# A change to a kernel

A Trainium2 kernel in Tile. Each change is traced through the code before it is run; then its result is given, and at the end why.

## The inputs

From the reference program:

~~~python
kernel_name = 'mk_adaln_ffn_d1_seqx_r2_fff9f0'
~~~

The reference program's inputs, by name, type and shape:

~~~text
x: float32 [4, 1024, 512]
cond_256: float32 [4, 128]
L0_cond_q_right: float32 [4, 128]
L0_cond_spectral_gate: float32 [1, 1, 1, 128]
L0_ffn_gate_w: float32 [8, 512]
L0_ffn_fc1_w: float32 [8, 2048, 512]
L0_ffn_fc1_b: float32 [8, 1, 2048]
L0_ffn_fc2_w: float32 [8, 2048, 512]
L0_ffn_fc2_b: float32 [8, 1, 512]
~~~

## The kernel

This version passes the check below. Parts that the changes do not touch are left out, as marked.

~~~python
from contextlib import ExitStack
import concourse.bass as bass
import concourse.tile as tile
from concourse import mybir
from concourse.ap import dram_disjoint_views
from concourse.masks import make_identity, make_upper_triangular
from concourse._compat import with_exitstack
F32 = mybir.dt.float32
BF16 = mybir.dt.bfloat16
F16 = mybir.dt.float16
I32 = mybir.dt.int32
AF = mybir.ActivationFunctionType
ALU = mybir.AluOpType
AX = mybir.AxisListType
PSUM = bass.MemoryType.PSUM
P = 128
D = 512
NJ = 4
E = 8
K = 2
H = 2048
N = 4096
NT = N // P
CAP = K * (N // E)
NS = E * CAP // P
HALF = 512
PER = HALF // P
NG = 4
HG = H // NG
HB = HG // 2
NHC = H // P
DB = D // 2
EPS = 1e-8
CW = 32
QT = P // CW
SIGN_L = ((1, -1, -1, -1), (1, 1, -1, 1), (1, 1, 1, -1), (1, -1, 1, 1))
SIGN_R = ((1, 1, 1, 1), (-1, 1, -1, 1), (-1, 1, 1, -1), (-1, -1, 1, 1))
# ... lines 38 to 50 left out
):
    nc = tc.nc
    V = nc.vector
    const = ctx.enter_context(tc.tile_pool(name="const", bufs=1))
    wpool = ctx.enter_context(tc.tile_pool(name="wpool", bufs=2))
    wsum = ctx.enter_context(tc.tile_pool(name="wsum", bufs=1))
    dram = ctx.enter_context(tc.tile_pool(name="dram", bufs=1, space=bass.MemoryType.DRAM))
    choice = dram.tile([N, 4], F32, name="choice")
    q_sb = const.tile([P, 33 + NJ * E], F32, name="q_sb")
    gw_sb = q_sb[:, 33:].rearrange("p (i e) -> p i e", e=E)
    b1_sb = const.tile([P, E, NHC], F32, name="b1_sb")
    nc.sync.dma_start(q_sb, small)
    nc.scalar.dma_start(b1_sb, b1)
    ident = const.tile([P, P], F32, name="ident")
    picked = const.tile([P, NT, 4], F32, name="picked")
    M = const.tile([P, NJ, NJ], F32, name="M")
    slot_tok = const.tile([P, NS], I32, name="slot_tok")
    slot_add = const.tile([P, NS], I32, name="slot_add")
    slot_cho = const.tile([P, NS], I32, name="slot_cho")
    def load_w1(k):
        e, g = divmod(k, NG)
        w = wpool.tile([P, 2, 2, 2, HB], F32, tag="w1", name=f"w1_{k}")
        nc.sync.dma_start(w, w1[e, g])
        return w
    def load_w2(k):
        e, g = divmod(k, NG)
        w = wpool.tile([P, 2, 2, D], F32, tag="w2", name=f"w2_{k}")
        nc.sync.dma_start(
            w, w2[e, g * HG : (g + 1) * HG, :].rearrange("(a c p) d -> p a c d", p=P, c=2)
        )
        return w
    def sums(pool, tag, k, shape, b11, b12, b21, b22, minus=False):
        t = [pool.tile(shape, F32, tag=f"{tag}{i}", name=f"{tag}{i}_{k}") for i in range(4)]
        G = nc.gpsimd
        steps = [
            lambda: G.tensor_tensor(t[0], b12, b11, ALU.subtract),
            lambda: G.tensor_tensor(t[1], b22, t[0], ALU.subtract),
            lambda: G.tensor_tensor(t[2], *((b12, b22) if minus else (b22, b12)), ALU.subtract),
            lambda: G.tensor_tensor(t[3], b21, t[1], ALU.subtract),
        ]
        return [b11, b21, b22, t[3], t[0], t[1], t[2]], steps
    def left1(k, w):
        s = [wsum.tile([P, 2, HB], F32, tag=f"s{i}", name=f"s{i}_{k}") for i in range(4)]
        G = nc.gpsimd
        steps = [
            lambda: G.tensor_tensor(s[0], w[:, 1, 0], w[:, 1, 1], ALU.add),
            lambda: G.tensor_tensor(s[1], s[0], w[:, 0, 0], ALU.subtract),
            lambda: G.tensor_tensor(s[2], w[:, 0, 0], w[:, 1, 0], ALU.subtract),
            lambda: G.tensor_tensor(s[3], w[:, 0, 1], s[1], ALU.subtract),
        ]
        return [w[:, 0, 0], w[:, 0, 1], s[3], w[:, 1, 1], s[0], s[1], s[2]], steps
    HS = HALF // 2
    def left_sub(k, n, block, tag=None):
        G = nc.gpsimd
        t = wsum.tile([P, 4, P], F32, tag=f"sub{tag or n}", name=f"sub{n}_{k}")
        def b(m, c):
            return block[:, c, m * P : (m + 1) * P]
        steps = [
            lambda: G.tensor_tensor(t[:, 0], b(1, 0), b(1, 1), ALU.add),
            lambda: G.tensor_tensor(t[:, 1], t[:, 0], b(0, 0), ALU.subtract),
            lambda: G.tensor_tensor(t[:, 2], b(0, 0), b(1, 0), ALU.subtract),
            lambda: G.tensor_tensor(t[:, 3], b(0, 1), t[:, 1], ALU.subtract),
        ]
        return [b(0, 0), b(0, 1), t[:, 3], b(1, 1), t[:, 0], t[:, 1], t[:, 2]], steps
    def right_sub(pool, e, n, block):
        t = pool.tile([P, 4, HS], F32, tag=f"xsub{n}", name=f"xsub{n}_{e}")
        def b(c, h):
            return block[:, c, h * HS : (h + 1) * HS]
        steps = [
            lambda: V.tensor_tensor(t[:, 0], b(0, 1), b(0, 0), ALU.subtract),
            lambda: V.tensor_tensor(t[:, 1], b(1, 1), t[:, 0], ALU.subtract),
            lambda: V.tensor_tensor(t[:, 2], b(1, 1), b(0, 1), ALU.subtract),
            lambda: V.tensor_tensor(t[:, 3], b(1, 0), t[:, 1], ALU.subtract),
        ]
        return [b(0, 0), b(1, 0), b(1, 1), t[:, 3], t[:, 0], t[:, 1], t[:, 2]], steps
    def right2(k, w):
        return sums(
            wsum,
            "t",
            k,
            [P, 2, DB],
            w[:, 0, :, :DB],
            w[:, 0, :, DB:],
            w[:, 1, :, :DB],
            w[:, 1, :, DB:],
            minus=True,
        )
    KE = K * E
    TG = 16
    GROUPS = NT // TG
    TC = 8
    BIG = 1.5 * 2.0**23
    PT = CAP // P
    WIDE = 40.0
    with ExitStack() as rctx:
        rctx.enter_context(tc.manual_schedule())
        rp = rctx.enter_context(tc.tile_pool(name="rp", bufs=1))
        xp = rctx.enter_context(tc.tile_pool(name="xp", bufs=GROUPS * NJ))
        gp = rctx.enter_context(tc.tile_pool(name="gp", bufs=2))
        oh = rctx.enter_context(tc.tile_pool(name="oh", bufs=2))
        rps = rctx.enter_context(tc.tile_pool(name="rps", bufs=2, space=PSUM))
        tps = rctx.enter_context(tc.tile_pool(name="tps", bufs=1, space=PSUM))
        def bank(pool, tag, n=""):
            return pool.tile([P, 512], F32, tag=tag, name=f"{tag}{n}")
        xb = {}
        for g in range(GROUPS):
            for j in range(NJ):
                xb[g, j] = xp.tile([P, QT, TG * CW], F32, tag="xb", name=f"xb{g}_{j}")
                nc.sync.dma_start(xb[g, j], xt[g, j])
        w1_next, w2_next = load_w1(0), load_w2(0)
        sign = rp.tile([P, 2, NJ, NJ], F32, name="sign")
# ... lines 162 to 167 left out
        eps = rp.tile([P, 1], F32, name="eps")
        V.memset(eps, EPS)
        PK = 2
        Gw = rp.tile([P, PK, NJ, CW], F32, name="Gw")
        V.memset(Gw, 0.0)
        make_identity(nc, ident)
        upper = rp.tile([P, P], BF16, name="upper")
        make_upper_triangular(nc, upper, 1.0, diag=False)
        ones = rp.tile([P, P], BF16, name="ones")
        nc.gpsimd.memset(ones, 1.0)
        def iota(shape, pattern, base, mult, name):
            i = rp.tile(shape, I32, name=name + "_i")
            nc.gpsimd.iota(i, pattern=pattern, base=base, channel_multiplier=mult)
            return i
        MID = N // 2
        TILES = [P, E, PT]
# ... lines 184 to 195 left out
        SUM = 4
        PAD = TG - SUM
        cnt = [
            [rp.tile([P, PAD + TG + 1, KE], BF16, name=f"cnt{g}_{i}") for i in range(3)]
# ... lines 200 to 205 left out
        ss = rp.tile([P, 2], F32, name="ss")
        sq = rp.tile([P, 2, NJ], F32, name="sq")
        for s in range(2):
            nc.scalar.activation(sq[:, s], q4[:, s, 0, :], AF.Square, accum_out=ss[:, s : s + 1])
        rt = rp.tile([P, 2], F32, name="rt")
        nc.scalar.activation(rt, ss, AF.Sqrt, bias=eps)
        LR = rp.tile([P, 2, NJ, NJ], F32, name="LR")
        V.tensor_tensor(LR, q4, sign, ALU.mult)
        CUBE = [P, NJ, NJ, NJ]
        prod = rp.tile(CUBE, F32, name="prod")
# ... lines 216 to 222 left out
        GC = [P, NJ, E, NJ]
        gprod = rp.tile(GC, F32, name="gprod")
# ... lines 225 to 230 left out
        G = rp.tile([P, NJ, E], F32, name="G")
        V.tensor_reduce(G, gprod, AX.X, ALU.add)
        rr = rp.tile([P, 2], F32, name="rr")
        V.reciprocal(rr, rt)
        rt2 = rp.tile([P, 2], F32, name="rt2")
# ... lines 236 to 238 left out
        norm = rp.tile([P, 1], F32, name="norm")
# ... lines 240 to 243 left out
        rev = rp.tile([P, E], F32, name="rev")
        V.tensor_copy(rev, rev_i)
        mid = (P - 1) / 2
        lane = rp.tile([P, P, TC, K], F16, name="lane")
        tile_no = rp.tile([P, E, PT, TC, K], F16, name="tile_no")
        for k in range(K):
            lane_f = rp.tile([P, P], F32, name=f"lane_f{k}")
# ... lines 251 to 258 left out
            tile_f = rp.tile(TILES, F32, name=f"tile_f{k}")
# ... lines 260 to 266 left out
        tok_f = rp.tile([P, NT], F32, name="tok_f")
        V.tensor_copy(tok_f, tok_i)
        tok_no = rp.tile([P, NT, K], F16, name="tok_no")
        V.tensor_copy(tok_no, tok_f.unsqueeze(2).to_broadcast([P, NT, K]))
        place = rp.tile([P, PT], F32, name="place")
# ... lines 272 to 275 left out
        second = rp.tile([P, NT], F32, name="second")
        rank_first = rp.tile([P, NT, K], F32, name="rank_first")
        tok_ps = bank(tps, "tok_ps")[:, : K * NS].rearrange("p (k s) -> p k s", k=K)
        BK = TG // PK
# ... lines 280 to 293 left out
        def turned(g):
            t = gp.tile([P, BK, CW], F32, tag="lt", name=f"lts{g}")
            V.transpose(t.rearrange("p t w -> p (t w)"), lt_ps[g])
            lg[g] = t[:, :, : PK * E].rearrange("p b (s e) -> p s b e", s=PK)
        def choose(g):
            ts = slice(g * TG, (g + 1) * TG)
            mask = cnt[g][0][:, PAD : PAD + TG].rearrange("p t (k e) -> p t k e", k=K)
            def over_e(a):
                return a.unsqueeze(2).to_broadcast(T8)
            mx = gp.tile([P, TG], F32, tag="mx", name=f"mx{g}")
            V.tensor_reduce(mx.rearrange("p (s b) -> p s b", s=PK), lg[g], AX.X, ALU.max)
            d = gp.tile(T8, F32, tag="d", name=f"d{g}")
# ... lines 306 to 313 left out
            ex = gp.tile(T8, F32, tag="ex", name=f"ex{g}")
            nc.scalar.activation(ex, d, AF.Exp)
            q = gp.tile(T8, F32, tag="q", name=f"q{g}")
            V.scalar_tensor_tensor(q, d, 0.0, revb, ALU.is_equal, ALU.mult)
            for k in range(K):
# ... lines 319 to 321 left out
                if k == 0:
                    V.scalar_tensor_tensor(ex, mask[:, :, 0, :], -2.0, ex, ALU.mult, ALU.add)
                    V.tensor_reduce(second[:, ts], ex, AX.X, ALU.max)
                    q = gp.tile(T8, F32, tag="q", name=f"q1{g}")
# ... lines 326 to 352 left out
        def places(g):
            each = [P, TG, K]
            r = gp.tile([P, TG, KE], F32, tag="r", name=f"r{g}")
# ... lines 356 to 358 left out
            loc = gp.tile(each, F32, tag="loc", name=f"loc{g}")
            V.tensor_reduce(loc, r.rearrange("p t (k e) -> p t k e", k=K), AX.X, ALU.add)
            h = gp.tile(each, F32, tag="h", name=f"h{g}")
            V.tensor_scalar(h, loc, 1.0 / P, BIG, ALU.mult, ALU.add)
            V.tensor_scalar(h, h, BIG, None, ALU.subtract)
            lo = gp.tile(each, F16, tag="lo", name=f"lo{g}")
            hi = gp.tile(each, F16, tag="hi", name=f"hi{g}")
# ... lines 366 to 370 left out
        A, W = {}, {}
        def one_hots(g, c, hi, lo, parts=1, by_tile=True):
            hi, lo = (
                a[:, c * TC : (c + 1) * TC].rearrange("p t k -> p (t k)") for a in (hi, lo)
            )
            tok = tok_no[:, g * TG + c * TC : g * TG + (c + 1) * TC].rearrange("p t k -> p (t k)")
            of_tile = [P, NS, TC * K]
            B = oh.tile(of_tile, F16, tag="B", name=f"B{g}_{c}")
            W[g, c] = oh.tile(of_tile, F16, tag="W", name=f"W{g}_{c}")
            A[g, c] = oh.tile([P, P, TC * K], F16, tag="A", name=f"A{g}_{c}")
            V.tensor_tensor(B, tile_no, hi.unsqueeze(1).to_broadcast(of_tile), ALU.is_equal)
            if by_tile:
                for t in range(TC):
# ... lines 384 to 387 left out
                    )
            else:
                V.tensor_tensor(W[g, c], B, tok.unsqueeze(1).to_broadcast(of_tile), ALU.mult)
            n = TC * K // parts
            for i in range(parts):
                part = slice(i * n, (i + 1) * n)
                V.tensor_tensor(
                    A[g, c][:, :, part],
                    lane[:, :, part],
                    lo[:, part].unsqueeze(1).to_broadcast([P, P, n]),
                    ALU.is_equal,
                )
        def tokens(g, c):
            for t in range(TC):
                for k in range(K):
                    nc.tensor.matmul(
                        tok_ps[:, k, :],
                        lhsT=A[g, c][:, :, t * K + k],
                        rhs=W[g, c][:, :, t * K + k],
                        start=g == 0 and c == 0 and t == 0 and k == 0,
                        stop=g == GROUPS - 1 and c == TG // TC - 1 and t == TC - 1,
                        skip_group_check=True,
                    )
        last = GROUPS - 1
# ... lines 412 to 426 left out
        total = rp.tile([P, KE], F32, name="total")
# ... lines 428 to 431 left out
        SE = [P, E, PT]
        placed = place.unsqueeze(1).to_broadcast(SE)
        left = [rp.tile(SE, F32, name=f"left{k}") for k in range(K)]
        has = rp.tile([P, K, E, PT], F32, name="has")
        any_ = rp.tile(SE, F32, name="any")
        has0 = has[:, 0]
        def of_e(k):
            return total[:, k * E : (k + 1) * E].unsqueeze(2).to_broadcast(SE)
        Q = nc.gpsimd
        Q.tensor_tensor(left[0], of_e(0), placed, ALU.subtract)
        Q.tensor_scalar(has0, left[0], 0.5, None, ALU.is_ge)
        Q.tensor_scalar(has[:, 1], has0, -1.0, 1.0, ALU.mult, ALU.add)
# ... lines 444 to 453 left out
        tok = rp.tile([P, K, NS], F32, name="tok")
        V.tensor_tensor(tok, tok_ps, has.rearrange("p k e s -> p k (e s)"), ALU.mult)
        tokf = rp.tile([P, NS], F32, name="tokf")
# ... lines 457 to 459 left out
        den = rp.tile([P, NT], F32, name="den")
# ... lines 461 to 464 left out
        t = rp.tile([P, NS], F32, name="t")
        V.tensor_scalar(t, tokf, -(P - 1) / 2, 1.0 / P, ALU.add, ALU.mult)
        V.tensor_scalar(t, t, BIG, None, ALU.add)
        V.tensor_scalar(t, t, BIG, None, ALU.subtract)
        u = rp.tile([P, NS], F32, name="u")
        V.scalar_tensor_tensor(u, t, -float(P), tokf, ALU.mult, ALU.add)
        V.scalar_tensor_tensor(u, u, float(NT), t, ALU.mult, ALU.add)
        V.tensor_copy(slot_cho, u)
    hp = ctx.enter_context(tc.tile_pool(name="hp", bufs=1))
    xdp = ctx.enter_context(tc.tile_pool(name="xdp", bufs=2))
    xtp = ctx.enter_context(tc.tile_pool(name="xtp", bufs=1))
    xgp = ctx.enter_context(tc.tile_pool(name="xgp", bufs=1))
    op = ctx.enter_context(tc.tile_pool(name="op", bufs=1))
    ap = ctx.enter_context(tc.tile_pool(name="ap", bufs=1))
    sp = ctx.enter_context(tc.tile_pool(name="sp", bufs=2))
    ps_x = ctx.enter_context(tc.tile_pool(name="ps_x", bufs=1, space=PSUM))
    ps_1 = ctx.enter_context(tc.tile_pool(name="ps_1", bufs=4, space=PSUM))
    ps_2 = ctx.enter_context(tc.tile_pool(name="ps_2", bufs=3, space=PSUM))
    SLOTS = CAP // P
    LEFT, RIGHT = slice(0, DB), slice(DB, D)
    STORED = (0, 1, 4, 5, 2, 3, 6, 7)
    NK = E * NG
    LAG = 2
    slots_of = [xgp.tile([P, PER, D], F32, name=f"rows{half}") for half in range(2)]
    def gather(e, st, src, at):
        t = slots_of[at // PER][:, at % PER]
        s = e * SLOTS + st
        nc.gpsimd.indirect_dma_start(
            out=t,
            out_offset=None,
            in_=src,
            in_offset=bass.IndirectOffsetOnAxis(ap=slot_tok[:, s : s + 1], axis=0),
        )
        return t
    def bank1(name):
        return ps_1.tile([P, HALF], F32, tag="p1", name=name)
    beside = [hp.tile([P, 4, 2, HALF], F32, name=f"beside{i}") for i in range(2)]
    unused = [hp.tile([P, 2, HALF], F32, name=f"hidden{i}") for i in range(3)]
    stored, turned_of = {}, {}
    out_of = dram_disjoint_views(out, SLOTS)
    class Rows:
        def __init__(self, e):
            self.e = e
            self.c = sp.tile([P, SLOTS, 4], F32, tag="c", name=f"c_{e}")
            self.w = sp.tile([P, SLOTS], F32, tag="w", name=f"w_{e}")
            self.rows = [None] * SLOTS
        def gather_choice(self, st):
            s = self.e * SLOTS + st
            nc.gpsimd.indirect_dma_start(
                out=self.c[:, st, :],
                out_offset=None,
                in_=choice,
                in_offset=bass.IndirectOffsetOnAxis(ap=slot_cho[:, s : s + 1], axis=0),
            )
        def gather_rows(self, st):
            assert self.e == E - 1 or STORED.index(st) in turned_of[self.e + 1]
            self.rows[st] = gather(self.e, st, out, STORED.index(st))
        def weights(self):
            mine = sp.tile([P, SLOTS, K], F32, tag="mine", name=f"mine_{self.e}")
            V.tensor_scalar(mine, self.c[:, :, K:], float(E - self.e), None, ALU.is_equal)
            V.tensor_tensor(mine, mine, self.c[:, :, :K], ALU.mult)
            V.tensor_reduce(self.w, mine, AX.X, ALU.add)
        def weigh(self, st, acc, columns=slice(0, D)):
            r = self.rows[st][:, columns]
            V.scalar_tensor_tensor(r, acc, self.w[:, st : st + 1], r, ALU.mult, ALU.add)
        def scatter(self, st):
            s = self.e * SLOTS + st
            stored.setdefault(self.e, set()).add(st)
            nc.gpsimd.indirect_dma_start(
                out=out_of[st],
                out_offset=bass.IndirectOffsetOnAxis(ap=slot_add[:, s : s + 1], axis=0),
                in_=self.rows[st],
                in_offset=None,
                bounds_check=N - 1,
                oob_is_err=False,
            )
        def store(self, st, acc):
            if self.e == E - 1:
                self.weigh(st, acc)
                self.scatter(st)
                return
            nc.scalar.activation(acc, acc, AF.Copy, scale=self.w[:, st : st + 1])
            r = self.rows[st]
            nc.gpsimd.tensor_tensor(r, acc, r, ALU.add)
            self.scatter(st)
    class Slots:
        def __init__(self, e):
            self.e = e
            self.a = xdp.tile([P, NJ, HALF], F32, tag="xa", name=f"xa_{e}")
            self.c = xtp.tile([P, 2, HALF], F32, tag="xc", name=f"xc_{e}")
            self.b = xdp.tile([P, 2, HALF], F32, tag="xb", name=f"xb_{e}")
            self.rotated = 0
        def gather(self, half):
            for st in range(half * PER, (half + 1) * PER):
                gather(self.e, st, x, st)
        def gather_ahead(self, t, half, st):
            s = self.e * SLOTS + half * PER + st
            nc.gpsimd.indirect_dma_start(
                out=t,
                out_offset=None,
                in_=xq,
                in_offset=bass.IndirectOffsetOnAxis(ap=slot_tok[:, s : s + 1], axis=0),
            )
        def exchange(self, t, half, at, b):
            assert self.e == 1 or all(
                STORED[half * PER + st] in stored[self.e - 2] for st in range(at, at + t.shape[1])
            )
            for q in range(QT):
                nc.sync.dma_start(
                    slots_of[half][
                        q * CW : (q + 1) * CW, at : at + t.shape[1], b * P : (b + 1) * P
                    ],
                    t[b * CW : (b + 1) * CW, :, q * P : (q + 1) * P],
                )
        def arrive(self, half, part):
            n = PER if half == 0 else 2
            t = self.a if half == 0 else self.b
            at = part // 2 * n
            if part % 2 == 0:
                return [
                    lambda st=st: self.gather_ahead(t[:, st], half, at + st) for st in range(n)
                ]
            return [lambda b=b: self.exchange(t, half, at, b) for b in range(QT)]
        def turn_squares(self, half, j, t):
            V.transpose(
                t.rearrange("p (a w) -> p a w", w=CW),
                slots_of[half].rearrange("p s (q j w) -> p j (s q) w", q=QT, j=NJ)[:, j],
            )
            if j == NJ - 1:
                for st in range(PER):
                    turned_of.setdefault(self.e, set()).add(half * PER + st)
        def steps(self, half):
            bank = {}
            def squares(j):
                bank[j] = self.bank(half, j, ps_x, "xps")
                self.turn_squares(half, j, bank[j])
            for j in range(NJ):
                yield lambda j=j: squares(j)
                if j == 0:
                    yield lambda: [self.add(half, i, 0, bank[0]) for i in range(2)]
                    yield lambda: [self.add(half, i, 0, bank[0]) for i in range(2, NJ)]
                    continue
                for i in range(NJ):
                    yield lambda i=i, j=j: self.add(half, i, j, bank[j])
        def of(self, half, i):
            return self.a[:, i] if half == 0 else (self.c[:, i] if i < 2 else self.b[:, i - 2])
        def bank(self, half, j, pool, tag):
            return pool.tile([P, HALF], F32, tag=tag, name=f"xps_{self.e}_{half}_{j}")
        def transpose(self, half, j, st, t):
            nc.tensor.transpose(
                t[:, st * P : (st + 1) * P], slots_of[half][:, st, j * P : (j + 1) * P], ident
            )
        def add(self, half, i, j, t):
            self.rotated += i == NJ - 1
            self.weighted(self.of(half, i), i, j, t)
        def weighted(self, to, i, j, t):
            if j == 0:
                nc.scalar.activation(to, t, AF.Copy, scale=M[:, i, 0:1])
            else:
                V.scalar_tensor_tensor(to, t, M[:, i, j : j + 1], to, ALU.mult, ALU.add)
        def factors(self):
            return sums(
                xtp,
                "x",
                self.e,
                [P, 2, HALF],
                self.a[:, :2],
                self.c,
                self.a[:, 2:],
                self.b,
            )
    now = [0, 0]
    background = []
    fetches = []
    def turn(n=1):
        for _ in range(n):
            if background:
                background.pop(0)()
        if fetches:
            fetches.pop(0)()
    def product2(out, st0, factors, n, first, tiles=range(2)):
        for m in tiles:
            for c in range(2):
                nc.tensor.matmul(
                    out[m] if isinstance(out, list) else out[:, m],
                    lhsT=factors[0][n][:, c, (st0 + m) * P : (st0 + m + 1) * P],
                    rhs=factors[1][n][:, c, :],
                    start=first and c == 0 and (m == 0 or isinstance(out, list)),
                    stop=c == 1,
                    skip_group_check=True,
                )
        if st0 + 2 == PER and 1 in tiles and n in (2, 4, 5):
            unused.append(factors[0][n])
            if n == 2 and waiting:
                background.insert(0, waiting.pop())
    waiting = []
    def chain(k):
        h11, h22, h21, r12 = (beside[k % 2][:, i] for i in range(4))
        s1, s2 = unused.pop(0), unused.pop(0)
        hidden[k] = [h11, h21, None, h22, s1, s2, r12]
        def last():
            hidden[k][2] = s4 = unused.pop(0)
            V.tensor_tensor(s4, h21, s2, ALU.subtract)
        background[:0] = [
            lambda: V.scalar_tensor_tensor(s1, r12, 0.0, h22, ALU.max, ALU.add),
            lambda: V.tensor_tensor(s2, s1, h11, ALU.subtract),
            lambda: V.scalar_tensor_tensor(r12, r12, 0.0, h11, ALU.max, ALU.subtract),
        ]
        (waiting if k else background).append(last)
    hidden = {}
    def relu(h):
        nc.scalar.activation(h, h, AF.Relu)
    def within(out, subs, n, i, first=False):
        nc.tensor.matmul(
            out,
            lhsT=subs[0][n][i],
            rhs=subs[1][n][i],
            start=first,
            stop=True,
            skip_group_check=True,
        )
    def layer1(k, factors, subs):
        e, g = divmod(k, NG)
        lo, hi = (b1_sb[:, e, g * 4 + 2 * a : g * 4 + 2 * a + 2] for a in range(2))
        h = beside[k % 2]
        h11, h22, h21, r12 = (h[:, i] for i in range(4))
        A, B = slice(0, HS), slice(HS, HALF)
        a = [bank1(f"a{m}_{k}") for m in range(2)]
        def half(out, m, n, first):
            for c in range(2):
                nc.tensor.matmul(
                    out,
                    lhsT=factors[0][n][:, c, m * P : (m + 1) * P],
                    rhs=factors[1][n][:, c, :],
                    start=first and c == 0,
                    stop=c == 1,
                    skip_group_check=True,
                )
        for m in range(2):
            half(a[m], m, 0, True)
            nc.scalar.activation(h11[:, m], a[m], AF.Identity, bias=lo[:, m : m + 1])
            if m == 1:
                nc.scalar.activation(r12[:, m], a[m], AF.Identity, bias=lo[:, m : m + 1])
                nc.scalar.activation(h21[:, m], a[m], AF.Identity, bias=hi[:, m : m + 1])
            yield
        def singles(bank, n, first=False):
            within(bank[:, A], subs, n, 1, first)
            within(bank[:, B], subs, n, 2)
        def both(bank, n, o, i, first=False):
            within(bank[:, A], subs, n, i, first)
            within(bank[:, B], subs, o, i)
        def add(two, m, half, bank):
            to = two[:, :, m, half]
            V.tensor_tensor(to, bank.rearrange("p (n s) -> p n s", n=2), to, ALU.add)
        def add_twice(two, bank):
            to = two[:, :, :, B]
            term = bank.rearrange("p (n s) -> p n s", n=2).unsqueeze(2).to_broadcast([P, 2, 2, HS])
            V.tensor_tensor(to, term, to, ALU.add)
        def add_to_both(two, m, half, term):
            to = two[:, :, m, half]
            V.tensor_tensor(to, term.unsqueeze(1).to_broadcast([P, 2, HS]), to, ALU.add)
        def add_twice_to_both(two, term):
            to = two[:, :, :, B]
            term = term.unsqueeze(1).unsqueeze(1).to_broadcast([P, 2, 2, HS])
            V.tensor_tensor(to, term, to, ALU.add)
        def add_pair(one, bank):
            V.tensor_tensor(one[:, 0], bank, one[:, 0], ALU.add)
        two, three = h[:, 0:3:2], h[:, 2:4]
        t5 = bank1(f"t5_{k}")
        singles(a[0], 5)
        nc.scalar.activation(r12[:, 0], a[0], AF.Identity, bias=lo[:, 0:1])
        within(t5[:, A], subs, 5, 0, True)
        yield
        singles(a[0], 6)
        nc.scalar.activation(h21[:, 0], a[0], AF.Identity, bias=hi[:, 0:1])
        within(t5[:, B], subs, 5, 4)
        add_to_both(three, 0, A, t5[:, A])
        yield
        t, u = bank1(f"t1_{k}"), bank1(f"u1_{k}")
        within(t5[:, A], subs, 5, 5)
        add_to_both(three, 0, B, t5[:, A])
        add_twice_to_both(three, t5[:, B])
        both(t, 1, 6, 0, True)
        add(two, 0, A, t)
        yield
        within(t5[:, A], subs, 5, 6)
        add_to_both(three, 1, B, t5[:, A])
        both(t, 1, 6, 5)
        add(two, 0, B, t)
        both(u, 1, 6, 4, True)
        add_twice(two, u)
        yield
        within(t5[:, A], subs, 5, 3)
        add_to_both(three, 1, A, t5[:, A])
        both(t, 1, 6, 6)
        add(two, 1, B, t)
        singles(u, 1, True)
        add_pair(h11, u)
        yield
        both(t, 1, 6, 3)
        add(two, 1, A, t)
        relu(h11)
        yield
        nc.scalar.activation(h22[:, 1], h21[:, 1], AF.Copy)
        two = h[:, 1:4:2]
        b, t4 = bank1(f"b_{k}"), bank1(f"t4_{k}")
        singles(b, 4, True)
        V.tensor_tensor(h22[:, 0], b, h21[:, 0], ALU.add)
        within(t4[:, A], subs, 4, 0, True)
        add_to_both(two, 0, A, t4[:, A])
        yield
        within(t4[:, A], subs, 4, 5)
        within(t4[:, B], subs, 4, 4)
        add_to_both(two, 0, B, t4[:, A])
        add_twice_to_both(two, t4[:, B])
        yield
        t, u = bank1(f"t3_{k}"), bank1(f"u3_{k}")
        singles(b, 2)
        within(t4[:, A], subs, 4, 6)
        add_to_both(two, 1, B, t4[:, A])
        both(t, 3, 2, 0, True)
        add_pair(r12, b)
        add(three, 0, A, t)
        yield
        within(t4[:, A], subs, 4, 3)
        add_to_both(two, 1, A, t4[:, A])
        relu(h22)
        both(t, 3, 2, 5)
        add(three, 0, B, t)
        both(u, 3, 2, 4, True)
        add_twice(three, u)
        yield
        both(t, 3, 2, 6)
        add(three, 1, B, t)
        singles(u, 3, True)
        add_pair(h21, u)
        yield
        both(t, 3, 2, 3)
        add(three, 1, A, t)
        relu(h21)
        chain(k)
        yield
    PAIRS = (slice(0, 2 * P), slice(2 * P, 4 * P))
    def layer1_plain(k, w, x):
        e, g = divmod(k, NG)
        lo, hi = (b1_sb[:, e, g * 4 + 2 * a : g * 4 + 2 * a + 2] for a in range(2))
        h11, h22, h21, r12 = (beside[k % 2][:, i] for i in range(4))
        for half in range(2):
            to = ((h11, lo, AF.Relu), (h21, hi, AF.Relu)) if half == 0 else (
                (h22, hi, AF.Relu), (r12, lo, AF.Identity))
            blocks = (0, 1) if half == 0 else (1, 0)
            ps = [[bank1(f"p{half}{n}{m}_{k}") for m in range(2)] for n in range(2)]
            read = None
            parts = PAIRS if half == 0 else (slice(0, HALF),)
            for at, i in ((at, i) for at in parts for i in range(NJ)):
                done = i == NJ - 1 and at.stop == HALF
                for n, block in enumerate(blocks):
                    for m in range(2):
                        nc.tensor.matmul(
                            ps[n][m][:, at],
                            lhsT=w[:, block, i // 2, i % 2, m * P : (m + 1) * P],
                            rhs=x.of(half, i)[:, at],
                            start=i == 0 and at.start == 0,
                            stop=i == NJ - 1,
                            skip_group_check=True,
                        )
                        if read:
                            read()
                            read = None
                        if done:
                            h, bias, func = to[n]
                            read = lambda h=h[:, m], ps=ps[n][m], func=func, b=bias[:, m : m + 1]: (
                                nc.scalar.activation(h, ps, func, bias=b)
                            )
                if done:
                    read()
                if half == 1 and done:
                    chain(k)
                if len(parts) == 1 or i % 2:
                    yield
    def first_layers():
        xs = Slots(0)
# ... lines 847 to 849 left out
        def banks(half):
            return [xs.bank(half, j, *((ps_x, "xps") if j == 3 else (ps_2, "p2"))) for j in range(NJ)]
        def rotated(half):
            t = banks(half)
            for st in range(PER):
                for j in range(NJ):
                    xs.transpose(half, j, st, t[j])
            for i in range(NJ):
                for j in range(NJ):
                    xs.add(half, i, j, t[j])
# ... lines 860 to 877 left out
        xf, fill = xs.factors()
        left_f, w1_t = None, None
        w1_of = {}
        lefts, right_subs = {}, {}
        TURN_OF_SUM = {8: 2, 11: 0, 12: 1, 13: 3}
        nxt = None
        ARRIVE = (
# ... lines 885 to 901 left out
        for k in range(NK):
            e, g = divmod(k, NG)
            if k + 1 < NK:
                w1_t = load_w1(k + 1)
                if k == 0:
                    loaded[1] = load_w2(1)
                w1_of[k + 1] = w1_t
                left_n, steps = left1(k + 1, w1_t)
            else:
                left_n, steps = None, []
            if g == 0 and e + 1 < E:
                nxt = Slots(e + 1)
            fill_n = []
            if g == NG - 1 and e + 1 < E:
                xf_n, fill_n = nxt.factors()
            if k == 0:
                rights[0], more = right2(0, w2_next)
                lefts[1], first_sub = left_sub(1, 1, w1_t[:, 0, 1])
                lefts[6], second_sub = left_sub(1, 6, left_n[6])
                for f in [*more, *steps, *first_sub, *second_sub]:
                    f()
            ahead = {i: [] for i in range(14)}
            def later(steps, turns):
                for f, i in zip(steps, turns):
                    ahead[i].append(f)
            if k:
                lefts[5], more = left_sub(k, 5, left_f[5], 4)
                later(more, (0, 0, 1, 1))
                for n, block, turns in (
                    (2, left_f[2], (2, 3, 4, 4)),
                    (3, w1_of[k][:, 1, 1], (4, 5, 5, 6)),
                ):
                    lefts[n], more = left_sub(k, n, block)
                    later(more, turns)
                if k == 1 or g == 0:
                    for n, turns in (
                        (5, (1, 2, 3, 4)),
                        (6, (2, 3, 4, 5)),
                        (4, (5, 6, 7, 9)),
                        (2, (6, 7, 10, 11)),
                        (3, (7, 10, 11, 12)),
                    ):
                        right_subs[n], more = right_sub(xtp, e, n, xf[n])
                        later(more, turns)
                if k == 1:
                    right_subs[1], more = right_sub(xtp, e, 1, xf[1])
                    later(more, (0, 0, 1, 1))
                its = dict(lefts)
                units = layer1(k, (left_f, xf), (its, right_subs))
            else:
                units = layer1_plain(k, w1_next, xs)
            for i, _ in enumerate(units):
                now[:] = k, i
                if k > 1 and i == 3:
                    loaded[k] = load_w2(k)
                if k:
                    if i == 8 and k + 1 < NK:
                        for n, block, turns in (
                            (1, w1_of[k + 1][:, 0, 1], (8, 8, 9, 9)),
                            (6, left_n[6], (9, 10, 10, 11)),
                        ):
                            lefts[n], more = left_sub(k + 1, n, block)
                            later(more, turns)
                        if g == NG - 1:
                            right_subs[1], more = right_sub(xtp, e + 1, 1, xf_n[1])
                            later(more, (10, 12, 12, 13))
                    if i == 6:
                        its[4], more = left_sub(k, 4, left_f[4])
                        later(more, (6, 6, 7, 7))
                    for f in ahead[i]:
                        f()
                if k == 0 and i == 2:
                    rotated(1)
                    for f in fill:
                        f()
                if k == 0 and i == 1:
                    nc.scalar.dma_start(choice.rearrange("(p t) c -> p t c", p=P), picked)
                    nc.scalar.dma_start(*(a.rearrange("(b r) d -> r b d", r=PT) for a in (out, x)))
                if e + 1 < E:
                    for part in ARRIVE[e > 0].get((g, i), ()):
                        fetches.extend(nxt.arrive(*part))
                    if (g, i) in (((1, 7), (2, 6)) if e else ((1, 11), (2, 6))):
                        background.extend(nxt.steps(g - 1))
                if k and left_n and i in TURN_OF_SUM:
                    steps[TURN_OF_SUM[i]]()
                if k and fill_n and i >= 10:
                    assert nxt.rotated == 2 * NJ
                    fill_n.pop(0)()
                yield
            left_f = left_n
            if g == NG - 1 and e + 1 < E:
                xf = xf_n
    loaded = {}
    rights = {}
    biases = {}
    def load_b2(e):
        b2_sb = op.tile([P, D], F32, tag="b2", name=f"b2_{e}")
        nc.gpsimd.dma_start(b2_sb, b2[e : e + 1, :].to_broadcast([P, D]))
        biases[e] = b2_sb.unsqueeze(1).to_broadcast([P, 4, D])
    def second_layers():
        accs, rows = {}, {}
        def banks(name, separate):
            if separate:
                return [bank1(f"{name}_{m}")[:, :DB] for m in range(2)]
            return ps_2.tile([P, 2, DB], F32, tag="p2", name=name)
        def add(to, a, b):
            if isinstance(a, list):
                for m in range(2):
                    V.tensor_tensor(to[:, m], a[m], b[:, m], ALU.add)
            else:
                V.tensor_tensor(to, a, b, ALU.add)
        def start(k, st0):
            e, g = divmod(k, NG)
            if g == 0:
                before = biases[e]
                accs[st0] = ap.tile([P, 4, D], F32, tag=f"acc{st0}", name=f"acc{st0}_{e}")
            else:
                before = accs[st0]
            a = banks(f"a2_{k}_{st0}", (k, st0) == units[-1])
            v1 = accs[st0][:, :2, :DB]
            product2(a, st0, (hidden[k], rights[k]), 0, True)
            add(v1, a, before[:, :2, :DB])
            return a, v1
        units = [(k, st0) for k in range(NK) for st0 in range(0, PER, 2)]
        a, v1 = start(0, 0)
        yield
        for n, (k, st0) in enumerate(units):
            e, g = divmod(k, NG)
            acc = accs[st0]
            before = biases[e] if g == 0 else acc
            factors = (hidden[k], rights[k])
            if g == 2 and st0 == 0:
                r = rows[e] = Rows(e)
                fetches.extend(lambda st=st, r=r: r.gather_choice(st) for st in range(SLOTS))
            if g == (NG - 1 if e + 1 < E else 2) and st0 == 0:
                fetches.extend(lambda st=st, r=rows[e]: r.gather_rows(st) for st in STORED)
            if g == NG - 1 and st0 == 0:
                background.append(rows[e].weights)
                if e + 1 < E:
# ... lines 1041 to 1045 left out
            b = ps_2.tile([P, 2, DB], F32, tag="p2", name=f"b2_{k}_{st0}")
            product2(b, st0, factors, 1, True)
            V.tensor_tensor(o11, b, v1, ALU.add)
            yield
            product2(a, st0, factors, 5, False)
            add(o12, a, i12)
            yield
            tiles = STORED[2 * st0 : 2 * st0 + 4]
            last = n + 1 == len(units)
            if last:
                while background or fetches:
                    turn()
                r = rows[e]
                for m in range(2):
                    r.weigh(tiles[m], o11[:, m], LEFT)
                    r.weigh(tiles[m], o12[:, m], RIGHT)
                    r.weigh(tiles[2 + m], i21[:, m], LEFT)
                b = banks("b_last", True)
                product2(b, st0, factors, 4, True)
                add(o22, b, i22)
                product2(a, st0, factors, 6, False)
# ... lines 1067 to 1077 left out
                return
            product2(b, st0, factors, 4, True)
            yield
            product2(a, st0, factors, 6, False)
            V.tensor_tensor(o22, a, i22, ALU.add)
            V.tensor_tensor(o22, b, o22, ALU.add)
            yield
            last_of_group = st0 + 2 == PER
            if last_of_group and k + 1 < NK:
                rights[k + 1], more = right2(k + 1, loaded[k + 1])
            ahead = start(*units[n + 1])
            yield
            product2(a, st0, factors, 3, False)
            V.tensor_tensor(o21, a, i21, ALU.add)
            if last_of_group and k + 1 < NK:
                for f in more[:3]:
                    f()
            yield
            product2(b, st0, factors, 2, False)
            V.tensor_tensor(o12, b, o12, ALU.add)
            if last_of_group and k + 1 < NK:
                more[3]()
            if g == NG - 1:
                for i, st in enumerate(tiles):
                    background.append(
                        lambda st=st, r=rows[e], a=acc[:, i, :]: r.store(st, a)
                    )
            yield
            a, v1 = ahead
    PACE = (
        [(1, 1)] * 2 + [(1, 1)] * 4 + [(0, 0)] + [(0, 1)] * 5 + [(1, 1), (0, 0)],
        [(1, 1)] * 4 + [(1, 2), (0, 2), (0, 0), (0, 1), (0, 1), (0, 0), (1, 1), (0, 0), (1, 1), (0, 0)],
        [(1, 1)] * 2 + [(2, 1)] * 2 + [(1, 2), (1, 1), (0, 0), (0, 1), (0, 1), (0, 0), (1, 1), (0, 0), (1, 1), (0, 0)],
        [(1, 1)] * 6 + [(0, 0)] + [(0, 1)] * 4 + [(1, 2), (1, 2), (1, 1)],
    )
    with tc.manual_schedule():
        first, second = first_layers(), second_layers()
        for _ in range(2 * NJ + LAG):
            next(first)
            turn()
        going = True
        while going:
            going = False
            for n, gen in enumerate((first, second)):
                if next(gen, "end") != "end":
                    going = True
                k, i = now
                turn(1 if k in (0, NK - 1) else PACE[3 if k == 1 else min(k % NG, 2)][i][n])
        while background:
            turn()
def kernel(**inputs):
    import numpy as np
    import concourse.bacc as bacc
    from concourse.bass_utils import run_bass_kernel_spmd
    a = {k: np.asarray(v) for k, v in inputs.items()}
    x = np.ascontiguousarray(a["x"]).reshape(N, D)
    cross = [i ^ k for i in range(NJ) for k in range(NJ)]
    small = np.concatenate(
        [
            a["cond_256"].T[:, cross],
            a["L0_cond_q_right"].T[:, cross],
            a["L0_cond_spectral_gate"].reshape(1, P).T,
            a["L0_ffn_gate_w"].reshape(E, NJ, P).transpose(2, 1, 0).reshape(P, NJ * E),
        ],
        axis=1,
    )
    laid = {
        "x": x,
        "xq": x.reshape(N, NJ, 4, 32).transpose(0, 2, 1, 3).reshape(N, D),
        "xt": x.reshape(2, 16, 4, 32, NJ, P).transpose(0, 4, 5, 2, 1, 3),
        "small": small,
        "b1": a["L0_ffn_fc1_b"].reshape(E, NHC, P).transpose(2, 0, 1),
        "w1": a["L0_ffn_fc1_w"].reshape(E, NG, 2, HB, 2, 2, P).transpose(0, 1, 6, 2, 4, 5, 3),
        "w2": a["L0_ffn_fc2_w"],
        "b2": a["L0_ffn_fc2_b"].reshape(E, D),
    }
    nc = bacc.Bacc("TRN2", target_bir_lowering=False, num_devices=1)
    arrays, args = {}, []
    for name, v in laid.items():
        v = np.ascontiguousarray(v)
        arrays[f"in_{name}_dram"] = v
        args.append(
            nc.dram_tensor(
                f"in_{name}_dram", v.shape, mybir.dt.from_np(v.dtype), kind="ExternalInput"
            ).ap()
        )
    args.append(nc.dram_tensor("out_0_dram", (N, D), F32, kind="ExternalOutput").ap())
    with tile.TileContext(nc) as tc:
        kernel_body(tc, *args)
    r = run_bass_kernel_spmd(nc, [arrays], core_ids=[0])
    return r.results[0]["out_0_dram"].reshape(4, 1024, D)
~~~

## The check

Each version is built for the chip and then run in the instruction-level simulator with its race detector on. The run must end, and the outputs must be finite and agree with the reference within bounds. A version can fail by a data race, a semaphore race, a deadlock, NaN or inf, wrong values, a read of memory that it has not written, or a refusal by the build. The simulator fills memory that was never written with NaN and refuses most reads of bytes that still belong to an earlier tile. Tile gives a tile its slot at its first write; tiles of one tag take their slots in the order in which the code first writes them, while other ready work may be reordered; a deadlock over slots is found when the kernel is built. The race detector takes semaphore waits and drains, with what follows from them, as order. Queue order serves between TensorE's matmuls and transposes, except in the row-tile case below; on another engine it does not order a compute instruction's write after an earlier compute instruction's read, whatever the distance. It also counts as data races, when nothing orders them, two engines on one PSUM bank and 32-partition quadrant, reads included; two matmuls from different row tiles of one tiling mode into one bank and quadrant; and two Pool instructions in which different Q7 cores both read or both write the same 16 partitions, the cores being counted from each operand's start partition. A wait on an engine's compute instruction covers its earlier compute instructions. Most reads of SBUF or PSUM bytes last written under another tensor's name are refused, padding included.

## Change 1, to the kernel above

~~~diff
--- before.py
+++ after.py
@@ -499,6 +499,9 @@
     def bank1(name):
         return ps_1.tile([P, HALF], F32, tag="p1", name=name)
     beside = [hp.tile([P, 4, 2, HALF], F32, name=f"beside{i}") for i in range(2)]
+    b1_over = const.tile([P, E, NG, 2], F32, name="b1_over")
+    by_half = b1_sb.rearrange("p e (g a m) -> p e g a m", a=2, m=2)
+    nc.gpsimd.tensor_tensor(b1_over, by_half[:, :, :, 1], by_half[:, :, :, 0], ALU.subtract)
     unused = [hp.tile([P, 2, HALF], F32, name=f"hidden{i}") for i in range(3)]
     stored, turned_of = {}, {}
     out_of = dram_disjoint_views(out, SLOTS)
@@ -686,6 +689,7 @@
     def layer1(k, factors, subs):
         e, g = divmod(k, NG)
         lo, hi = (b1_sb[:, e, g * 4 + 2 * a : g * 4 + 2 * a + 2] for a in range(2))
+        over = b1_over[:, e, g]
         h = beside[k % 2]
         h11, h22, h21, r12 = (h[:, i] for i in range(4))
         A, B = slice(0, HS), slice(HS, HALF)
@@ -705,7 +709,6 @@
             nc.scalar.activation(h11[:, m], a[m], AF.Identity, bias=lo[:, m : m + 1])
             if m == 1:
                 nc.scalar.activation(r12[:, m], a[m], AF.Identity, bias=lo[:, m : m + 1])
-                nc.scalar.activation(h21[:, m], a[m], AF.Identity, bias=hi[:, m : m + 1])
             yield
         def singles(bank, n, first=False):
             within(bank[:, A], subs, n, 1, first)
@@ -720,6 +723,8 @@
             to = two[:, :, :, B]
             term = bank.rearrange("p (n s) -> p n s", n=2).unsqueeze(2).to_broadcast([P, 2, 2, HS])
             V.tensor_tensor(to, term, to, ALU.add)
+        def add_once(to, term):
+            V.tensor_tensor(to, term, to, ALU.add)
         def add_to_both(two, m, half, term):
             to = two[:, :, m, half]
             V.tensor_tensor(to, term.unsqueeze(1).to_broadcast([P, 2, HS]), to, ALU.add)
@@ -729,71 +734,72 @@
             V.tensor_tensor(to, term, to, ALU.add)
         def add_pair(one, bank):
             V.tensor_tensor(one[:, 0], bank, one[:, 0], ALU.add)
-        two, three = h[:, 0:3:2], h[:, 2:4]
+        two, three, four = h[:, 0:3:2], h[:, 2:4], h[:, 1:4:2]
         t5 = bank1(f"t5_{k}")
         singles(a[0], 5)
         nc.scalar.activation(r12[:, 0], a[0], AF.Identity, bias=lo[:, 0:1])
         within(t5[:, A], subs, 5, 0, True)
         yield
-        singles(a[0], 6)
-        nc.scalar.activation(h21[:, 0], a[0], AF.Identity, bias=hi[:, 0:1])
         within(t5[:, B], subs, 5, 4)
-        add_to_both(three, 0, A, t5[:, A])
-        yield
-        t, u = bank1(f"t1_{k}"), bank1(f"u1_{k}")
+        add_once(r12[:, 0, A], t5[:, A])
+        yield
         within(t5[:, A], subs, 5, 5)
-        add_to_both(three, 0, B, t5[:, A])
-        add_twice_to_both(three, t5[:, B])
+        add_once(r12[:, 0, B], t5[:, A])
+        add_once(r12[:, :, B], t5[:, B].unsqueeze(1).to_broadcast([P, 2, HS]))
+        yield
+        u = bank1(f"u1_{k}")
+        within(t5[:, A], subs, 5, 6)
+        add_once(r12[:, 1, B], t5[:, A])
+        singles(u, 6, True)
+        V.scalar_tensor_tensor(h21[:, 0], u, over[:, 0:1], r12[:, 0], ALU.add, ALU.add)
+        yield
+        t = bank1(f"t1_{k}")
+        within(t5[:, A], subs, 5, 3)
+        add_once(r12[:, 1, A], t5[:, A])
+        nc.scalar.activation(h21[:, 1], r12[:, 1], AF.Identity, bias=over[:, 1:2])
         both(t, 1, 6, 0, True)
         add(two, 0, A, t)
         yield
-        within(t5[:, A], subs, 5, 6)
-        add_to_both(three, 1, B, t5[:, A])
         both(t, 1, 6, 5)
         add(two, 0, B, t)
         both(u, 1, 6, 4, True)
         add_twice(two, u)
         yield
-        within(t5[:, A], subs, 5, 3)
-        add_to_both(three, 1, A, t5[:, A])
+        b, t4 = bank1(f"b_{k}"), bank1(f"t4_{k}")
         both(t, 1, 6, 6)
         add(two, 1, B, t)
         singles(u, 1, True)
         add_pair(h11, u)
+        singles(b, 4, True)
+        V.tensor_tensor(h22[:, 0], b, h21[:, 0], ALU.add)
+        within(t4[:, A], subs, 4, 0, True)
+        add_to_both(four, 0, A, t4[:, A])
         yield
         both(t, 1, 6, 3)
         add(two, 1, A, t)
         relu(h11)
-        yield
         nc.scalar.activation(h22[:, 1], h21[:, 1], AF.Copy)
-        two = h[:, 1:4:2]
-        b, t4 = bank1(f"b_{k}"), bank1(f"t4_{k}")
-        singles(b, 4, True)
-        V.tensor_tensor(h22[:, 0], b, h21[:, 0], ALU.add)
-        within(t4[:, A], subs, 4, 0, True)
-        add_to_both(two, 0, A, t4[:, A])
-        yield
         within(t4[:, A], subs, 4, 5)
         within(t4[:, B], subs, 4, 4)
-        add_to_both(two, 0, B, t4[:, A])
-        add_twice_to_both(two, t4[:, B])
+        add_to_both(four, 0, B, t4[:, A])
         yield
         t, u = bank1(f"t3_{k}"), bank1(f"u3_{k}")
         singles(b, 2)
-        within(t4[:, A], subs, 4, 6)
-        add_to_both(two, 1, B, t4[:, A])
+        add_twice_to_both(four, t4[:, B])
         both(t, 3, 2, 0, True)
         add_pair(r12, b)
         add(three, 0, A, t)
         yield
-        within(t4[:, A], subs, 4, 3)
-        add_to_both(two, 1, A, t4[:, A])
-        relu(h22)
+        within(t4[:, A], subs, 4, 6)
+        add_to_both(four, 1, B, t4[:, A])
         both(t, 3, 2, 5)
         add(three, 0, B, t)
         both(u, 3, 2, 4, True)
         add_twice(three, u)
         yield
+        within(t4[:, A], subs, 4, 3)
+        add_to_both(four, 1, A, t4[:, A])
+        relu(h22)
         both(t, 3, 2, 6)
         add(three, 1, B, t)
         singles(u, 3, True)
@@ -928,24 +934,24 @@
                 lefts[5], more = left_sub(k, 5, left_f[5], 4)
                 later(more, (0, 0, 1, 1))
                 for n, block, turns in (
-                    (2, left_f[2], (2, 3, 4, 4)),
-                    (3, w1_of[k][:, 1, 1], (4, 5, 5, 6)),
+                    (2, left_f[2], (2, 2, 3, 4)),
+                    (3, w1_of[k][:, 1, 1], (6, 7, 7, 8)),
                 ):
                     lefts[n], more = left_sub(k, n, block)
                     later(more, turns)
                 if k == 1 or g == 0:
                     for n, turns in (
                         (5, (1, 2, 3, 4)),
-                        (6, (2, 3, 4, 5)),
-                        (4, (5, 6, 7, 9)),
-                        (2, (6, 7, 10, 11)),
-                        (3, (7, 10, 11, 12)),
+                        (6, (4, 5, 5, 7)),
+                        (4, (7, 7, 9, 9)),
+                        (2, (7, 8, 9, 11)),
+                        (3, (8, 9, 11, 12)),
                     ):
                         right_subs[n], more = right_sub(xtp, e, n, xf[n])
                         later(more, turns)
                 if k == 1:
                     right_subs[1], more = right_sub(xtp, e, 1, xf[1])
-                    later(more, (0, 0, 1, 1))
+                    later(more, (2, 3, 4, 5))
                 its = dict(lefts)
                 units = layer1(k, (left_f, xf), (its, right_subs))
             else:
@@ -964,10 +970,10 @@
                             later(more, turns)
                         if g == NG - 1:
                             right_subs[1], more = right_sub(xtp, e + 1, 1, xf_n[1])
-                            later(more, (10, 12, 12, 13))
-                    if i == 6:
+                            later(more, (11, 12, 12, 13))
+                    if i == 5:
                         its[4], more = left_sub(k, 4, left_f[4])
-                        later(more, (6, 6, 7, 7))
+                        later(more, (5, 5, 6, 6))
                     for f in ahead[i]:
                         f()
                 if k == 0 and i == 2:
@@ -976,11 +982,12 @@
                         f()
                 if k == 0 and i == 1:
                     nc.scalar.dma_start(choice.rearrange("(p t) c -> p t c", p=P), picked)
+                if k == 1 and i == 13:
                     nc.scalar.dma_start(*(a.rearrange("(b r) d -> r b d", r=PT) for a in (out, x)))
                 if e + 1 < E:
                     for part in ARRIVE[e > 0].get((g, i), ()):
                         fetches.extend(nxt.arrive(*part))
-                    if (g, i) in (((1, 7), (2, 6)) if e else ((1, 11), (2, 6))):
+                    if (g, i) in ((1, 7), (2, 6)):
                         background.extend(nxt.steps(g - 1))
                 if k and left_n and i in TURN_OF_SUM:
                     steps[TURN_OF_SUM[i]]()
@@ -1106,9 +1113,9 @@
             a, v1 = ahead
     PACE = (
         [(1, 1)] * 2 + [(1, 1)] * 4 + [(0, 0)] + [(0, 1)] * 5 + [(1, 1), (0, 0)],
-        [(1, 1)] * 4 + [(1, 2), (0, 2), (0, 0), (0, 1), (0, 1), (0, 0), (1, 1), (0, 0), (1, 1), (0, 0)],
-        [(1, 1)] * 2 + [(2, 1)] * 2 + [(1, 2), (1, 1), (0, 0), (0, 1), (0, 1), (0, 0), (1, 1), (0, 0), (1, 1), (0, 0)],
-        [(1, 1)] * 6 + [(0, 0)] + [(0, 1)] * 4 + [(1, 2), (1, 2), (1, 1)],
+        [(1, 1)] * 4 + [(0, 0), (1, 2), (0, 0), (1, 1), (0, 1), (1, 1), (0, 0), (0, 1), (2, 1), (0, 1)],
+        [(1, 1)] * 2
+        + [(1, 2), (0, 1), (0, 0), (1, 2), (0, 0), (1, 1), (0, 1), (1, 1), (0, 0), (0, 1), (2, 1), (0, 1)],
     )
     with tc.manual_schedule():
         first, second = first_layers(), second_layers()
@@ -1122,7 +1129,7 @@
                 if next(gen, "end") != "end":
                     going = True
                 k, i = now
-                turn(1 if k in (0, NK - 1) else PACE[3 if k == 1 else min(k % NG, 2)][i][n])
+                turn(1 if k in (0, NK - 1) else PACE[min(k % NG, 2)][i][n])
         while background:
             turn()
 def kernel(**inputs):
~~~

### Trace

1. The hunks, in the diff's order.
- `b1_over`: new const tile [P,8,4,2] F32, 256 bytes per partition, written by one Pool subtract from `b1_sb`.
- `layer1`: `over`; the `h21[:, 1]` activation is dropped; `add_once` and `four` are new; r12 is finished first and h21 is derived from it. Segments and `p1` banks are reordered.
- Turns of `left_sub` and `right_sub` change (tags `sub*`, `xsub*`). `its[4]` moves to i == 5.
- The x to out copy moves from k=0, i=1 to k=1, i=13.
- `nxt.steps` start at (1,7) for e=0 too. `PACE` has three lists, without the k == 1 case.
- `TURN_OF_SUM = {8: 2, 11: 0, 12: 1, 13: 3}` is in no hunk.

2. `b1_over`: `b1_sb` is loaded whole, and "(g a m)" is 4·2·2 = 16 = NHC. Both inputs and the output are SBUF, so Pool may run it. The write precedes every `over` read. Closed.

3. New `layer1` segments, counted by yields:
- 0, 1: halves.
- 2: singles 5 and (5,0).
- 3: (5,4).
- 4: (5,5).
- 5: u, (5,6), singles 6, h21[0].
- 6: t, (5,3), h21[1], pair (1,6) index 0.
- 7: indices 5 and 4.
- 8: b, t4, index 6, singles 1 and 4, (4,0).
- 9: `both(t, 1, 6, 3)`, (4,5), (4,4).
- 10: t3, singles 2.
- 11: (4,6), index 5 and index 4 of (3,2).
- 12: (4,3), `relu(h22)`, index 6, singles 3.
- 13: last pair and chain.

That is 14. The `PACE` lists have 2+4+1+5+2, 4+10 and 2+12 entries, 14 each. No index overrun.

4. Are the values the same? For m=0, r12 holds a0 + singles 5 + lo + the t5 terms. h21 = u + (hi−lo) + r12, which is a0 + singles 5 + singles 6 + hi + t5. For m=1, h21 = r12 + over, equal to the old result. Terms of `two` reach h21 only from segment 6, after both h21 halves exist. h22[0] copies h21[0] in 8, after its A (6), B (7) and twice-B (7) terms. h22[1] copies in 9, after (1,A). The `three` adds begin in 10. `relu(h22)` in 12 follows every `four` add. The algebra holds. The `scalar_tensor_tensor` has one PSUM tensor input, as VectorE allows.

5. `p1`, four banks: a0, a1, t5, u fill them. t in 6 takes a1, last read in 1. b in 8 takes a0 (last read in 2), t4 takes t5 (last read in 6). Live in 8: u, t, b, t4. t3 in 10 and u3 in 11 take u and t, last used in 8 and 9. No bank cycle.

6. Sub-block readiness. Body i is emitted after segment i.
- right 5 at 1,2,3,4 serves 3,4,5,6.
- right 6 at 4,5,5,7 serves index 5 in 7, 6 in 8, 3 in 9.
- right 1 at k=1 is done by 5.
- right 4 at 7,7,9,9 serves 9, 11, 12.
- right 2 and right 3 have t1 by 9, t2 by 11, t3 by 12, serving 11, 12, 13.
- left 2 is ready by 4, left 3 by 8, left 4 by 6.

Every producer precedes its consumer in the code.

7. Do left 5 and left 4, which share tag `sub4`, overlap? Left 4 is first written in body 5. Left 5's tile is last read by (5,6) in segment 5, because index 3 of `left_sub` is `b(1, 1)`, the raw block. They meet exactly without overlap.

8. That raw block raises another question: which storage do indices 0, 1 and 3 read? `left1` returns `[..., s[0], s[1], s[2]]`, so `left_f[6]` is `s[2]` and `left_f[4]` is `s[0]`. Thus (6,3) has its lhsT in tile `s2_k`, and (4,3) has it in `s0_k`. `wsum` has `bufs=1`, one slot for each of tags s0 to s3.
- Before the change, (6,3) stood in segment 7 and body 8 wrote `s2_{k+1}`; (4,3) stood in 11 and body 11 wrote `s0_{k+1}`. Both fitted.
- After it, at k=1, body 8 runs `steps[2]()`, the first write of `s2_2`, while `both(t, 1, 6, 3)` in segment 9 still reads `s2_1`.
- Likewise body 11 first writes `s0_2`, and (4,3) reads `s0_1` in segment 12.

The other two tags: s1 written at 12 against (5,3) in 6, and s3 at 13 against (2,3) in 13, both fit.

9. What follows? The slot of `s2_1` is released only after all its accessors, and one of those is emitted after the write that needs the slot. This region is under `tc.manual_schedule()`. If the written order is held, the Pool subtract cannot get its slot before a matmul behind it has been placed, and the build finds no way on. If only each engine's own order were held, PE could pass the blocked Pool write: between body 8 and segment 9 no Pool result emitted after it seems to be needed by PE. The printed lines do not show which applies. Overwriting is excluded, since the release covers all accessors.

10. Remaining places. `xsub1` for e+1 is written from 11, after (1,3) in 9. `x0` is written from 10, after raw reads of xf[4] in 8; `x3` at 13, after singles 3 in 12. The out copy still precedes the first `gather_rows`, emitted with second-layer k=3.

11. The `nxt.rotated` assert: each `steps` has 18 items. From (1,7) to (2,5) the turns give 21, four of them for the chain, leaving one item. From (2,6) to (3,9) they give 26 against 1+18+4. The assert holds. The `ARRIVE` lines are left out, so the earlier start at (1,7) for e=0 cannot be checked against its fetches.

12. Weighing: arithmetic, banks and sub-block readiness hold. The one definite break is that `TURN_OF_SUM` stayed while (6,3) and (4,3) moved past it, first met at k=1, body 8. The forecast is a slot deadlock found at build. The doubt is whether the builder lets PE run past the blocked Pool write.

Verdict before the run: it deadlocks (chance of passing: 27 in 100).

### Result

The version read memory that it had not written, or went out of bounds.

~~~text
RuntimeError: Attempt to read data for sbuf tensor xsub1_1_1518 (id: 196) accessed memory that's potentially conflicting with
  - xsub1_0_810 (line 116, id: 152)
~~~

## Trying a fix

The message says that a read of `xsub1_1` met bytes that still belong to `xsub1_0`; line 116 and id 152 are of `xsub1_0`, id 196 of `xsub1_1`. In k=3, body 8 binds `right_subs[1]` to the tile for e=1, whose first write waits for body 11. `layer1` for e=0 holds that same dictionary, while `its` is a copy. Moving `both(t, 1, 6, 3)` from segment 7 to segment 9 set the fault off: (1,3) now takes index 3 of the new, unwritten tile. Every g=3 with a following expert repeats it. With (1,3) in segment 9, the repair must keep the old binding through segment 9. A copy at the call does this for all right entries and leaves the order alone; the others are bound before that call. Step 10 checked writes only.

~~~diff
--- before.py
+++ after.py
@@ -954,5 +954,5 @@
                     later(more, (2, 3, 4, 5))
                 its = dict(lefts)
-                units = layer1(k, (left_f, xf), (its, right_subs))
+                units = layer1(k, (left_f, xf), (its, dict(right_subs)))
             else:
                 units = layer1_plain(k, w1_next, xs)
~~~

Segment 9 now reads `xsub1_0`, complete since k=1, and body 11 writes `xsub1_1` after that read, so its slot waits only for earlier work. No tile, bank or byte is added. The late reads of `s2` and `s0` from step 8 remain, yet the failing version got past the build with them, and the patch adds no wait there. The remaining doubt is a later fault that the stopped run hid, or a left-out line. A pass is likely. Chance of passing: 88 in 100.

The patched version passed the check.

The run confirms the cause and the patch, though not on a chip: the copy keeps the right operands bound for the whole of `layer1`, and the unwritten tile is no longer read. It cures the fault and gives up nothing of the change; no instruction or turn moves. The printed code shows no other place to mend, since `lefts` is already copied. The pass also shows that `s2` and `s0` do not deadlock.

## Why change 1 failed

The deciding rule is the check's refusal to read bytes that still belong to an earlier tile; the order comes from the code. Before the change, `both(t, 1, 6, 3)` stood in segment 7, ahead of the rebinding in body 8, so the shared dictionary still gave the old tile. No use of right 1 then came after body 8.

On a chip the harm is likely nil (not run): one slot and the same `t[:, 3]` offset give the matmul the `xsub1_0` values it should have, since nothing overwrites them before body 13's VectorE write of `t[:, 3]`, which comes later and touches the bytes the matmul read. That rests on dependency tracking, which no printed page states for a read before the first write.

The trace in hindsight. Step 10 missed the fault: "`xsub1` for e+1 is written from 11, after (1,3) in 9" is true of the writes, but it took for granted that segment 9 still reads the old one. The contrast between `dict(lefts)` and bare `right_subs` showed otherwise. Step 6's "Every producer precedes its consumer" is false for right 1 at g == NG - 1 with a following expert.

Step 8 read the crossing of `s2` and `s0` rightly and step 9 left its outcome open, but step 12 and the verdict made a deadlock of it. The patched version keeps `TURN_OF_SUM` and the same segments, so it has that crossing and still builds and passes. The likely reason is the one step 9 itself left open: the Pool write waits for its slot while TensorE goes on to the matmul, which needs nothing behind that write. Calling it "The one definite break" in step 12 went beyond that evidence.

To carry over. When a use moves later in a generator that looks up a shared dictionary or list, check when the entry is rebound as well as when the new tile is written; a copied dictionary beside an uncopied one marks the place.
